# Rescheduling the early layernorm units: when x tiles are loaded, measured and split during the adjacency front phase

A Trainium2 kernel in raw Bass, reviewed for correctness before it was run.

## The reference

~~~python
import numpy as np
import jax
import jax.numpy as jnp
def _softmax(x, axis=-1):
    return jax.nn.softmax(x, axis=axis)
def _gelu(x):
    return jax.nn.gelu(x, approximate=True)
def _silu(x):
    return jax.nn.silu(x)
def _sigmoid(x):
    return jax.nn.sigmoid(x)
def _layernorm(x, axis=-1, eps=1e-05):
    m = jnp.mean(x, axis=axis, keepdims=True)
    v = jnp.var(x, axis=axis, keepdims=True)
    return (x - m) / jnp.sqrt(v + eps)
def _scatter_add(tgt, idx, src, axis=0):
    return tgt.at[idx].add(src)
def _segment_sum(src, seg, n):
    return jax.ops.segment_sum(src, seg, n)
kernel_name = 'mk_adj_preln_d1_adj_r2_3937d6'
def setup_inputs(seed: int=0):
    np.random.seed(seed)
    _w = jnp.asarray
    def _rec_inputs():
        import jax
        import jax.numpy as jnp
        _gk = jax.random.key(seed)
        x = 7.22e-05 + 1 * jax.random.normal(jax.random.fold_in(_gk, 1), (8, 2048, 128), jnp.float32)
        _a = jax.random.bernoulli(jax.random.fold_in(_gk, 2), 0.000976562, (2048, 2048))
        _a = jnp.logical_or(_a, jnp.swapaxes(_a, -1, -2))
        _a = jnp.logical_or(_a, jnp.eye(2048, dtype=bool))
        _af = _a.astype(jnp.float32)
        _af = _af * jax.random.uniform(jax.random.fold_in(_gk, 3), (2048, 2048), jnp.float32, 0.05, 0.119748)
        adj = _af
        return (x, adj)
    x, adj = _rec_inputs()
    def _L0_gnn_setup():
        import jax, jax.numpy as jnp
        import numpy as np
        B, N, F_IN, F_OUT = (8, 2048, 128, 128)
        key = jax.random.key(seed)
        k1, k2, k3 = jax.random.split(key, 3)
        H = jax.random.normal(k1, (B, N, F_IN), dtype=jnp.float32)
        W = jax.random.normal(k2, (F_IN, F_OUT), dtype=jnp.float32) * (1.0 / np.sqrt(F_IN))
        A = jax.random.normal(k3, (N, N), dtype=jnp.float32) * (1.414 * np.sqrt(2.0 / (N + N)))
        return {'H': H, 'W': W, 'A': A}
    _L0_gnn_all = _L0_gnn_setup()
    _L0_gnn_in = {k: v for k, v in _L0_gnn_all.items() if k in ('W',)}
    del _L0_gnn_all
    return {'x': x, 'adj': adj, 'L0_gnn_W': _L0_gnn_in['W']}
def reference(x, adj, L0_gnn_W):
    import jax
    import jax.numpy as jnp
    def _L0_gnn_ref(H, W, A):
        import jax, jax.numpy as jnp
        import numpy as np
        B, N, F_IN, F_OUT = (8, 2048, 128, 128)
        HW = jnp.einsum('bnf,fo->bno', H, W)
        A_norm = jax.nn.relu((A + A.T) * 0.5)
        D = jnp.sum(A_norm, axis=1)
        D_safe = jnp.where(D > 0, D, 1.0)
        d_inv_sqrt = jnp.where(D > 0, D_safe ** (-0.5), 0.0)
        DAD = d_inv_sqrt[:, None] * A_norm * d_inv_sqrt[None, :]
        L_norm = jnp.eye(N, dtype=H.dtype) - DAD
        out = jnp.einsum('nm,bmo->bno', L_norm, HW)
        return jax.nn.relu(out)
    h = jnp.maximum(_layernorm(x, axis=-1), 0.0)
    x = x + _L0_gnn_ref(h, L0_gnn_W, adj)
    return x
_drawn_inputs = setup_inputs
def setup_inputs(seed=0):
    import zlib
    import numpy as np
    out = dict(_drawn_inputs(seed))
    spreads = {}
    factors = {}
    for name, (base, spread) in spreads.items():
        noise = np.random.default_rng([zlib.crc32(name.encode()), seed]).standard_normal(out[name].shape)
        drawn = base * np.exp(spread * noise) if base else spread * noise
        out[name] = jnp.asarray(drawn.astype(out[name].dtype))
    for name, factor in factors.items():
        out[name] = (out[name] * factor).astype(out[name].dtype)
    return out
~~~

## The kernel before

This version passed the check below.

~~~python
from contextlib import ExitStack
import concourse.bass as bass
from concourse import mybir
from concourse.alu_op_type import AluOpType as ALU
F32 = mybir.dt.float32
F16 = mybir.dt.float16
U32 = mybir.dt.uint32
ACT = mybir.ActivationFunctionType
AX_X = mybir.AxisListType.X
P = 128
GRP = 4
WIDE = GRP * P
EPS = 1e-5
H_SCALE = 2.0 ** 10
W_SCALE = 2.0 ** 10
G_SCALE = 2.0 ** -18
DVE_MIRRORS = (1, 3)
LN_BATCH = 2
LN_SLOTS = 4
LN_OPS = 7
SPARES = 2
LEAD = 6
PAIR = 2
W_AT = (3, 5)
ACCS = 6
XN = 2
SUMS = 3
def gnn_layer(nc, x, adj, w, out):
    B, N, F = x.shape
    T = N // P
    G = T // GRP
    QUARTERS = B // PAIR
    UNITS = T // PAIR
    STAGES = QUARTERS * G
    TILES = STAGES * PAIR
    STEPS = G * T
    assert (QUARTERS, F, w.shape[1]) == (4, P, P)
    steps = [(0, 0), (0, 1), (1, 1), (0, 2), (1, 2), (0, 3), (1, 3), (2, 3), (2, 2), (3, 3)]
    pairs = [s for s, (i, j) in enumerate(steps) if i < j]
    done = {p: min(p + 1, len(steps) - 1) for p in pairs}
    mirrors_at = {s: [p for p in pairs if done[p] == s] for s in range(len(steps))}
    FRONT = len(steps)
    x_step = [0, 0, 1, 2, 9, 9, 9, 9]
    stat_slot = [-9,-9,-8,-7,-1, -1, 0, 0]
    h_slot = [-7, -6, -5, -5, 0, 2, 4, 6]
    h_slot += [16 + 6 * k for k in range(UNITS)] + [68 + 6 * k for k in range(2 * UNITS)]
    stat_slot += [h_slot[UNITS + k - k % LN_BATCH] - 8 + k % LN_BATCH for k in range(3 * UNITS)]
    h_at, stat_at = {}, {}
    for u in range(QUARTERS * UNITS):
        h_at.setdefault(h_slot[u], []).append(u)
        stat_at.setdefault(stat_slot[u], []).append(u)
    assert [u for slot in sorted(h_at) for u in h_at[slot]] == list(range(QUARTERS * UNITS))
    assert [u for slot in sorted(stat_at) for u in stat_at[slot]] == list(range(QUARTERS * UNITS))
    x_v = x.rearrange("(h b) (u i p) f -> h u i p b f", b=PAIR, i=PAIR, p=P)
    x_rows = x.rearrange("b (g i p) f -> b g p i f", i=GRP, p=P)
    out_rows = out.rearrange("b (g i p) f -> b g p i f", i=GRP, p=P)
    adj_v = adj.rearrange("(i k p) m -> i p k m", k=GRP, p=P)
    with ExitStack() as ctx:
        def sb(name, shape, dt=F32):
            return ctx.enter_context(nc.sbuf_tensor(name, shape, dt))
        def sem(name):
            return ctx.enter_context(nc.semaphore(name))
        S = sb("S", [P, T, N])
        L16 = S[:].bitcast(F16)
        hbuf = sb("hbuf", [P, QUARTERS * UNITS, 2, WIDE], F16)
        spare = sb("spare", [P, SPARES, WIDE], F16)
        xn = sb("xn", [P, XN, WIDE])
        g16 = sb("g16", [P, 2, 2, WIDE], F16)
        res = sb("res", [P, 2, WIDE])
        sums = sb("sums", [P, SUMS, WIDE])
        dsv = sb("dsv", [P, 2, WIDE])
        ident = sb("ident", [P, P])
        w16 = sb("w16", [P, 2, P], F16)
        svec = sb("svec", [P, P])
        stats = sb("stats", [P, 2, GRP, 6])
        mv = sb("mv", [P, LN_SLOTS, GRP, 2])
        lnt = sb("lnt", [P, 2, 4, LN_BATCH * GRP])
        mhalf = sb("mhalf", [P, LN_BATCH * GRP])
        dsafe = sb("dsafe", [P, T])
        dpos = sb("dpos", [P, T])
        dneg = sb("dneg", [P, T])
        dminus = sb("dminus", [P, T])
        gmax = sb("gmax", [P, 4])
        ones, w_abs, w_raw, w_inv = (res[:, 0, i * P:(i + 1) * P] for i in range(4))
        w_sum, w_sb = (res[:, 1, i * P:(i + 1) * P] for i in range(2))
        deg = xn[:, 0, 0:4 * T].rearrange("p (i t) -> p i t", i=4)
        deg_part = xn[:, 1, 0:T * G].rearrange("p (t c) -> p t c", t=T)
        ps = ctx.enter_context(nc.psum_tensor("ps", [P, 8, WIDE], F32))
        def x_buf(u, b0=0, b1=GRP):
            home = hbuf[:, u + 2 * UNITS if u < 2 * UNITS else u].rearrange("p c w -> p (c w)").bitcast(F32)
            return home[:, b0 * P:b1 * P]
        def xn_buf(u, b0=0, b1=GRP):
            return x_buf(u, b0, b1) if u < 2 * UNITS else xn[:, u % XN, b0 * P:b1 * P]
        def l_hi(t):
            if t < SPARES:
                return spare[:, t, :]
            g, mt = (t - SPARES) // T, (t - SPARES) % T
            return L16[:, mt, (2 * g + 1) * WIDE:(2 * g + 2) * WIDE]
        def l_lo(t):
            return L16[:, t % T, 2 * (t // T) * WIDE:(2 * (t // T) + 1) * WIDE]
        def s_piece(t):
            return S[:, t % T, (t // T) * WIDE:(t // T + 1) * WIDE]
        adj_in = [[sem(f"adj_in{i}_{j}") for j in range(G)] for i in range(G)]
        w_in = sem("w_in")
        x_in = [sem(f"x_in{u}") for u in range(2 * UNITS)]
        x2_in = [sem(f"x2_in{s}") for s in range(4)]
        sums_in = [sem(f"sums_in{s}") for s in range(SUMS)]
        out_done = [sem(f"out_done{s}") for s in range(SUMS)]
        ident_zero = sem("ident_zero")
        ident_ready = sem("ident_ready")
        w_chain = sem("w_chain")
        w_summed = sem("w_summed")
        a_turned = sem("a_turned")
        a_added = sem("a_added")
        s_ready = sem("s_ready")
        m_turned = sem("m_turned")
        m_taken_act = sem("m_taken_act")
        m_taken_dve = sem("m_taken_dve")
        deg_chain = sem("deg_chain")
        deg_safe = sem("deg_safe")
        deg_root = sem("deg_root")
        max_ready = sem("max_ready")
        max_turned = sem("max_turned")
        d_ready = sem("d_ready")
        stats_raw = sem("stats_raw")
        stats_ready = sem("stats_ready")
        ln_chain = sem("ln_chain")
        xn_ready = sem("xn_ready")
        h_hi_ready = sem("h_hi_ready")
        h_lo_ready = sem("h_lo_ready")
        s_diag = sem("s_diag")
        l_hi_ready = sem("l_hi_ready")
        l_lo_ready = sem("l_lo_ready")
        acc_done = sem("acc_done")
        g_hi_ready = sem("g_hi_ready")
        g_lo_ready = sem("g_lo_ready")
        prod_done = sem("prod_done")
        prod_taken = sem("prod_taken")
        dsv_ready = sem("dsv_ready")
        sum_ready = sem("sum_ready")
        def wait_x(eng, u):
            if u < 2 * UNITS:
                eng.wait_ge(x_in[u], 16 * PAIR)
            else:
                eng.wait_ge(x2_in[u % 4], 16 * PAIR * ((u - 2 * UNITS) // 4 + 1))
        block = ctx.enter_context(nc.Block())
        @block.sync
        def _(sp):
            def load_x(u):
                done = x_in[u] if u < 2 * UNITS else x2_in[u % 4]
                for i in range(PAIR):
                    sp.dma_start(x_buf(u, PAIR * i, PAIR * (i + 1)).rearrange("p (b f) -> p b f", b=PAIR),
                                 x_v[u // UNITS, u % UNITS, i]).then_inc(done, 16)
            def load_sums(e):
                s, b = e // PAIR, e % PAIR
                sp.dma_start(sums[:, e % SUMS, :].rearrange("p (i f) -> p i f", i=GRP),
                             x_rows[PAIR * (s // G) + b, s % G]).then_inc(sums_in[e % SUMS], 16)
            def store_sums(e):
                s, b = e // PAIR, e % PAIR
                sp.wait_ge(sum_ready, e + 1)
                sp.dma_start(out_rows[PAIR * (s // G) + b, s % G],
                             sums[:, e % SUMS, :].rearrange("p (i f) -> p i f", i=GRP)).then_inc(out_done[e % SUMS], 16)
            def load_adj(i, j):
                sp.dma_start(S[:, GRP * i:GRP * (i + 1), j * WIDE:(j + 1) * WIDE],
                             adj_v[i][:, :, j * WIDE:(j + 1) * WIDE]).then_inc(adj_in[i][j], 16)
            sp.dma_start(w_raw, w).then_inc(w_in, 16)
            for s, (i, j) in enumerate(steps):
                load_adj(i, j)
                if i < j:
                    load_adj(j, i)
                for u in range(UNITS):
                    if x_step[u] == s:
                        load_x(u)
            for u in range(UNITS, 2 * UNITS):
                load_x(u)
            for e in range(SUMS):
                load_sums(e)
            def reload_x(k):
                sp.wait_ge(h_hi_ready, k + 1)
                sp.wait_ge(h_lo_ready, k + 1)
                if k >= 4:
                    sp.wait_ge(x2_in[k % 4], 16 * PAIR * (k // 4))
                load_x(2 * UNITS + k)
            for k in range(UNITS):
                reload_x(k)
            for e in range(TILES):
                for k in range(UNITS, 2 * UNITS):
                    if h_slot[k] // T == e / PAIR:
                        reload_x(k)
                store_sums(e)
                if e + SUMS < TILES:
                    sp.wait_ge(out_done[e % SUMS], 16 * (e // SUMS + 1))
                    load_sums(e + SUMS)
            for s in range(SUMS):
                sp.wait_ge(out_done[s], 16 * ((TILES - 1 - s) // SUMS + 1))
        @block.gpsimd
        def _(pool):
            nc.gpsimd.memset(ident[:], 0.0).then_inc(ident_zero, 1)
            nc.gpsimd.memset(mhalf[:], -0.5).then_inc(ident_zero, 1)
            pool.wait_ge(ident_zero, 2)
            nc.gpsimd.affine_select(out=ident[:], in_=ident[:], compare_op=ALU.not_equal, fill=1.0, base=0,
                                    pattern=[[-1, P]], channel_multiplier=1).then_inc(ident_ready, 1)
            def normalise(first):
                k = first // LN_BATCH
                slot = first % LN_SLOTS
                neg_mean, v, y, t = (lnt[:, k % 2, i, :] for i in range(4))
                mean, var = (mv[:, slot:slot + LN_BATCH, :, i].rearrange("p u b -> p (u b)") for i in range(2))
                at = LN_OPS * k
                pool.wait_ge(stats_ready, first + LN_BATCH)
                nc.gpsimd.tensor_scalar(v, var, 1.0, EPS, ALU.mult, ALU.add).then_inc(ln_chain, 1)
                nc.gpsimd.tensor_scalar(neg_mean, mean, -1.0, 0.0, ALU.mult, ALU.add).then_inc(ln_chain, 1)
                pool.wait_ge(ln_chain, at + 1)
                nc.gpsimd.tensor_tensor(y, v, mhalf[:], ALU.pow).then_inc(ln_chain, 1)
                pool.wait_ge(ln_chain, at + 3)
                nc.gpsimd.tensor_tensor(t, v, y, ALU.mult).then_inc(ln_chain, 1)
                pool.wait_ge(ln_chain, at + 4)
                nc.gpsimd.tensor_tensor(t, t, y, ALU.mult).then_inc(ln_chain, 1)
                pool.wait_ge(ln_chain, at + 5)
                nc.gpsimd.tensor_scalar(t, t, -0.5 * H_SCALE, 1.5 * H_SCALE, ALU.mult, ALU.add).then_inc(ln_chain, 1)
                pool.wait_ge(ln_chain, at + 6)
                nc.gpsimd.tensor_tensor(y, y, t, ALU.mult).then_inc(ln_chain, 1)
                pool.wait_ge(ln_chain, at + 7)
                for u in range(first, first + LN_BATCH):
                    if u >= 2 * UNITS + XN:
                        pool.wait_ge(h_lo_ready, u - XN + 1)
                    for b in range(GRP):
                        c = (u - first) * GRP + b
                        last = nc.gpsimd.tensor_scalar(xn_buf(u, b, b + 1), x_buf(u, b, b + 1), neg_mean[:, c:c + 1],
                                                       y[:, c:c + 1], ALU.add, ALU.mult)
                    last.then_inc(xn_ready, 1)
            def scale_rows(s):
                if s >= 2:
                    pool.wait_ge(prod_taken, PAIR * (s - 1))
                g = s % G
                nc.gpsimd.tensor_tensor(
                    dsv[:, s % 2, :].rearrange("p (i f) -> p i f", i=GRP),
                    svec[:].unsqueeze(1).to_broadcast([P, GRP, P]),
                    dpos[:, GRP * g:GRP * (g + 1)].unsqueeze(2).to_broadcast([P, GRP, P]),
                    ALU.mult).then_inc(dsv_ready, 1)
            def add_x(e):
                pool.wait_ge(prod_taken, e + 1)
                pool.wait_ge(sums_in[e % SUMS], 16 * (e // SUMS + 1))
                nc.gpsimd.tensor_tensor(sums[:, e % SUMS, :], res[:, e % 2, :], sums[:, e % SUMS, :],
                                        ALU.add).then_inc(sum_ready, 1)
            for u in range(0, UNITS, LN_BATCH):
                normalise(u)
            pool.wait_ge(d_ready, 2)
            for s in range(2):
                scale_rows(s)
            for tau in range(T * STAGES):
                for u in stat_at.get(tau - 1, []):
                    if u > UNITS and u % LN_BATCH == LN_BATCH - 1:
                        normalise(u - LN_BATCH + 1)
                s = tau // T
                if s and tau % T in W_AT:
                    add_x(PAIR * (s - 1) + W_AT.index(tau % T))
                    if tau % T == W_AT[-1] and s + 1 < STAGES:
                        scale_rows(s + 1)
            for b in range(PAIR):
                add_x(TILES - PAIR + b)
        @block.scalar
        def _(act):
            act.wait_ge(ident_ready, 1)
            nc.scalar.activation(gmax[:, 3:4], ident[:, 0:1], ACT.Sqrt)
            def relu_s(s, k):
                i, j = steps[s]
                n = GRP * j + k
                act.wait_ge(a_added, GRP * s + k + 1)
                piece = S[:, n, i * WIDE:(i + 1) * WIDE]
                nc.scalar.activation(piece, piece, ACT.Relu, accum_out=deg_part[:, n, i:i + 1]).then_inc(s_ready, 1)
            def take_mirror(s, k):
                i, j = steps[s]
                r = GRP * i + k
                act.wait_ge(m_turned, GRP * pairs.index(s) + k + 1)
                nc.scalar.activation(S[:, r, j * WIDE:(j + 1) * WIDE], ps[:, 4 + k, :], ACT.Copy,
                                     accum_out=deg_part[:, r, j:j + 1]).then_inc(m_taken_act, 1)
            def split_h_hi(u):
                act.wait_ge(xn_ready, u + 1)
                nc.scalar.activation(hbuf[:, u, 0, :], xn_buf(u), ACT.Relu).then_inc(h_hi_ready, 1)
            def split_l_hi(t):
                if t >= SPARES:
                    act.wait_ge(l_lo_ready, t - SPARES + 1)
                g, mt = t // T, t % T
                if mt // GRP == g:
                    act.wait_ge(s_diag, mt + 1)
                nc.scalar.activation(l_hi(t), s_piece(t), ACT.Copy, scale=dneg[:, mt:mt + 1]).then_inc(l_hi_ready, 1)
            def split_g_hi(e):
                act.wait_ge(acc_done, e + 1)
                if e >= 2:
                    act.wait_ge(prod_done, e - 1)
                nc.scalar.activation(g16[:, e % 2, 0, :], ps[:, e % ACCS, :], ACT.Copy,
                                     scale=G_SCALE).then_inc(g_hi_ready, 1)
            for s in range(len(steps)):
                for k in range(GRP):
                    relu_s(s, k)
                    for p in mirrors_at[s]:
                        if k not in DVE_MIRRORS:
                            take_mirror(p, k)
                for u in h_at.get(s - FRONT, []):
                    split_h_hi(u)
            act.wait_ge(deg_safe, 1)
            nc.scalar.activation(deg[:, 1, :], dsafe[:], ACT.Sqrt).then_inc(deg_root, 1)
            act.wait_ge(d_ready, 1)
            for t in range(LEAD):
                split_l_hi(t)
            for tau in range(T * STAGES):
                s = tau // T
                if s and tau % T < PAIR:
                    split_g_hi(PAIR * (s - 1) + tau % T)
                if tau + LEAD < STEPS:
                    split_l_hi(tau + LEAD)
                for u in h_at.get(tau, []):
                    split_h_hi(u)
            for b in range(PAIR):
                split_g_hi(TILES - PAIR + b)
        @block.vector
        def _(dve):
            def statistics(u):
                wait_x(dve, u)
                if u >= LN_SLOTS:
                    dve.wait_ge(xn_ready, u - LN_SLOTS + 1)
                for b in range(GRP):
                    nc.vector.bn_stats(stats[:, u % 2, b, :], x_buf(u, b, b + 1)).then_inc(stats_raw, 1)
                for b in range(GRP):
                    dve.wait_ge(stats_raw, GRP * u + b + 1)
                    last = nc.vector.bn_aggr(mv[:, u % LN_SLOTS, b, :], stats[:, u % 2, b, :])
                last.then_inc(stats_ready, 1)
            def split_h_lo(u):
                dve.wait_ge(h_hi_ready, u + 1)
                nc.vector.scalar_tensor_tensor(hbuf[:, u, 1, :], xn_buf(u), 0.0, hbuf[:, u, 0, :], ALU.max,
                                               ALU.subtract).then_inc(h_lo_ready, 1)
            def add_transposed(s, k):
                i, j = steps[s]
                dve.wait_ge(a_turned, GRP * s + (k + 1 if i < j else GRP))
                piece = S[:, GRP * j + k, i * WIDE:(i + 1) * WIDE]
                nc.vector.tensor_tensor(piece, ps[:, k, :], piece, ALU.add).then_inc(a_added, 1)
            def take_mirror(s, k):
                i, j = steps[s]
                r = GRP * i + k
                dve.wait_ge(m_turned, GRP * pairs.index(s) + k + 1)
                nc.vector.tensor_scalar(S[:, r, j * WIDE:(j + 1) * WIDE], ps[:, 4 + k, :], 0.0, None, ALU.max, ALU.add,
                                        accum_out=deg_part[:, r, j:j + 1]).then_inc(m_taken_dve, 1)
            def take_diag(mt):
                d = S[:, mt, mt * P:(mt + 1) * P]
                nc.vector.scalar_tensor_tensor(d, ident[:], dminus[:, mt:mt + 1], d, ALU.mult, ALU.add).then_inc(s_diag, 1)
            def split_l_lo(t):
                dve.wait_ge(l_hi_ready, t + 1)
                nc.vector.scalar_tensor_tensor(l_lo(t), s_piece(t), dneg[:, t % T:t % T + 1], l_hi(t), ALU.mult,
                                               ALU.subtract).then_inc(l_lo_ready, 1)
            def split_g_lo(e):
                dve.wait_ge(g_hi_ready, e + 1)
                nc.vector.scalar_tensor_tensor(g16[:, e % 2, 1, :], ps[:, e % ACCS, :], G_SCALE, g16[:, e % 2, 0, :],
                                               ALU.mult, ALU.subtract).then_inc(g_lo_ready, 1)
            def take_product(e):
                dve.wait_ge(prod_done, e + 1)
                dve.wait_ge(dsv_ready, e // PAIR + 1)
                if e >= 2:
                    dve.wait_ge(sum_ready, e - 1)
                nc.vector.scalar_tensor_tensor(res[:, e % 2, :], ps[:, 6 + e % 2, :], 0.0, dsv[:, e // PAIR % 2, :],
                                               ALU.max, ALU.mult).then_inc(prod_taken, 1)
            nc.vector.memset(ones, 1.0).then_inc(w_chain, 1)
            dve.wait_ge(w_in, 16)
            nc.vector.scalar_tensor_tensor(w_abs, w_raw, -1.0, w_raw, ALU.mult, ALU.max).then_inc(w_chain, 1)
            dve.wait_ge(w_summed, 1)
            nc.vector.tensor_scalar(w_sum, ps[:, 6, 0:P], 1e-30, None, ALU.max).then_inc(w_chain, 1)
            dve.wait_ge(w_chain, 3)
            nc.vector.tensor_scalar(w_sum.bitcast(U32), w_sum.bitcast(U32), 0x7F800000, None,
                                    ALU.bitwise_and).then_inc(w_chain, 1)
            dve.wait_ge(w_chain, 4)
            nc.vector.reciprocal(w_inv, w_sum).then_inc(w_chain, 1)
            nc.vector.tensor_scalar(svec[:], w_sum, 1.0 / (H_SCALE * W_SCALE * G_SCALE), None, ALU.mult)
            dve.wait_ge(w_chain, 5)
            nc.vector.scalar_tensor_tensor(w_sb, w_raw, W_SCALE, w_inv, ALU.mult, ALU.mult).then_inc(w_chain, 1)
            dve.wait_ge(w_chain, 6)
            nc.vector.tensor_copy(w16[:, 0, :], w_sb).then_inc(w_chain, 1)
            dve.wait_ge(w_chain, 7)
            nc.vector.tensor_tensor(w16[:, 1, :], w_sb, w16[:, 0, :], ALU.subtract).then_inc(w_chain, 1)
            for s in range(len(steps)):
                for k in range(GRP):
                    add_transposed(s, k)
                for p in mirrors_at[s]:
                    for k in DVE_MIRRORS:
                        take_mirror(p, k)
                for u in stat_at.get(s - FRONT, []):
                    statistics(u)
                for u in h_at.get(s - 1 - FRONT, []):
                    split_h_lo(u)
            D, root, y, t = (deg[:, i, :] for i in range(4))
            top, scale, unscale = (gmax[:, i:i + 1] for i in range(3))
            dve.wait_ge(s_ready, GRP * len(steps))
            dve.wait_ge(m_taken_act, (GRP - len(DVE_MIRRORS)) * len(pairs))
            dve.wait_ge(m_taken_dve, len(DVE_MIRRORS) * len(pairs))
            nc.vector.reduce_sum(D, deg_part, AX_X).then_inc(deg_chain, 1)
            dve.wait_ge(deg_chain, 1)
            nc.vector.scalar_tensor_tensor(dsafe[:], D, 0.0, D, ALU.is_le, ALU.add).then_inc(deg_safe, 1)
            dve.wait_ge(deg_safe, 1)
            nc.vector.reduce_max(top, dsafe[:], AX_X).then_inc(max_ready, 1)
            nc.vector.tensor_scalar(dminus[:], dsafe[:], -1.0, None, ALU.mult).then_inc(deg_chain, 1)
            dve.wait_ge(deg_root, 1)
            nc.vector.reciprocal(y, root).then_inc(deg_chain, 1)
            dve.wait_ge(deg_chain, 3)
            nc.vector.tensor_tensor(t, dsafe[:], y, ALU.mult).then_inc(deg_chain, 1)
            dve.wait_ge(max_turned, 1)
            nc.vector.reduce_max(top, ps[:, 4, 0:P], AX_X).then_inc(deg_chain, 1)
            dve.wait_ge(deg_chain, 4)
            nc.vector.tensor_tensor(t, t, y, ALU.mult).then_inc(deg_chain, 1)
            dve.wait_ge(deg_chain, 5)
            nc.vector.tensor_scalar(unscale.bitcast(U32), top.bitcast(U32), 1, 0x7F800000, ALU.logical_shift_right,
                                    ALU.bitwise_and).then_inc(deg_chain, 1)
            dve.wait_ge(deg_chain, 6)
            nc.vector.tensor_scalar(t, t, -0.5, 1.5, ALU.mult, ALU.add).then_inc(deg_chain, 1)
            dve.wait_ge(deg_chain, 7)
            nc.vector.reciprocal(scale, unscale).then_inc(deg_chain, 1)
            dve.wait_ge(deg_chain, 8)
            nc.vector.tensor_tensor(y, y, t, ALU.mult).then_inc(deg_chain, 1)
            take_diag(0)
            dve.wait_ge(deg_chain, 10)
            nc.vector.tensor_scalar(dneg[:], y, scale, -2.0 ** (13 - 64), ALU.mult, ALU.mult).then_inc(d_ready, 1)
            nc.vector.tensor_scalar(dpos[:], y, unscale, 2.0 ** (64 - 13), ALU.mult, ALU.mult).then_inc(d_ready, 1)
            dve.wait_ge(d_ready, 1)
            for tau in range(T * STAGES):
                s = tau // T
                if tau == 0:
                    for t in range(LEAD):
                        take_diag(t + 1)
                        split_l_lo(t)
                if s and tau % T < PAIR:
                    split_g_lo(PAIR * (s - 1) + tau % T)
                if tau + LEAD < STEPS:
                    split_l_lo(tau + LEAD)
                if s and tau % T in W_AT:
                    take_product(PAIR * (s - 1) + W_AT.index(tau % T))
                for u in h_at.get(tau, []):
                    split_h_lo(u)
                if tau < T - LEAD - 1:
                    take_diag(tau + LEAD + 1)
                for u in stat_at.get(tau, []):
                    statistics(u)
            for b in range(PAIR):
                split_g_lo(TILES - PAIR + b)
                take_product(TILES - PAIR + b)
        @block.tensor
        def _(pe):
            pe.wait_ge(w_chain, 2)
            nc.tensor.matmul(ps[:, 6, 0:P], ones, w_abs, start=True, stop=True).then_inc(w_summed, 1)
            pe.wait_ge(ident_ready, 1)
            def turn_adj(s, k):
                i, j = steps[s]
                n = GRP * j + k
                if s:
                    pe.wait_ge(a_added, GRP * (s - 1) + k + 1)
                for q in range(GRP):
                    last = nc.tensor.transpose(ps[:, k, q * P:(q + 1) * P], S[:, GRP * i + q, n * P:(n + 1) * P], ident[:])
                last.then_inc(a_turned, 1)
            def turn_mirror(s, k):
                i, j = steps[s]
                r, p = GRP * i + k, pairs.index(s)
                if p:
                    if k in DVE_MIRRORS:
                        pe.wait_ge(m_taken_dve, len(DVE_MIRRORS) * (p - 1) + DVE_MIRRORS.index(k) + 1)
                    else:
                        by_act = [q for q in range(GRP) if q not in DVE_MIRRORS]
                        pe.wait_ge(m_taken_act, len(by_act) * (p - 1) + by_act.index(k) + 1)
                for q in range(GRP):
                    last = nc.tensor.transpose(ps[:, 4 + k, q * P:(q + 1) * P], S[:, GRP * j + q, r * P:(r + 1) * P], ident[:])
                last.then_inc(m_turned, 1)
            for s, (i, j) in enumerate(steps):
                pe.wait_ge(adj_in[i][j], 16)
                if i < j:
                    pe.wait_ge(adj_in[j][i], 16)
                for k in range(GRP):
                    turn_adj(s, k)
                for p in mirrors_at[s]:
                    pe.wait_ge(s_ready, GRP * (p + 1))
                    for k in range(GRP):
                        turn_mirror(p, k)
            pe.wait_ge(max_ready, 1)
            nc.tensor.transpose(ps[:, 4, 0:P], gmax[:, 0:1].to_broadcast([P, P]), ident[:]).then_inc(max_turned, 1)
            def products(s, mt, blocks):
                g = s % G
                u, t = s // G * UNITS + mt // PAIR, g * T + mt
                for b in blocks:
                    e = PAIR * s + b
                    if mt == 0 and e >= ACCS:
                        pe.wait_ge(g_lo_ready, e - ACCS + 1)
                    acc, at = ps[:, e % ACCS, :], (mt % PAIR * PAIR + b) * P
                    h_hi, h_lo = (hbuf[:, u, i, at:at + P] for i in range(2))
                    nc.tensor.matmul(acc, h_hi, l_hi(t), start=(mt == 0), stop=False)
                    nc.tensor.matmul(acc, h_hi, l_lo(t), start=False, stop=False)
                    last = nc.tensor.matmul(acc, h_lo, l_hi(t), start=False, stop=(mt == T - 1))
                    if mt == T - 1:
                        last.then_inc(acc_done, 1)
            def multiply_w(e):
                pe.wait_ge(g_lo_ready, e + 1)
                if e == 0:
                    pe.wait_ge(w_chain, 8)
                if e >= 2:
                    pe.wait_ge(prod_taken, e - 1)
                for i in range(GRP):
                    acc, cols = ps[:, 6 + e % 2, i * P:(i + 1) * P], slice(i * P, (i + 1) * P)
                    nc.tensor.matmul(acc, g16[:, e % 2, 0, cols], w16[:, 0, :], start=True, stop=False)
                    nc.tensor.matmul(acc, g16[:, e % 2, 0, cols], w16[:, 1, :], start=False, stop=False)
                    last = nc.tensor.matmul(acc, g16[:, e % 2, 1, cols], w16[:, 0, :], start=False, stop=True)
                last.then_inc(prod_done, 1)
            for s in range(STAGES - 1):
                for mt in range(T):
                    if s < G:
                        pe.wait_ge(l_lo_ready, s * T + mt + 1)
                    if s % G == 0 and mt % PAIR == 0:
                        pe.wait_ge(h_lo_ready, s // G * UNITS + mt // PAIR + 1)
                    products(s, mt, range(PAIR))
                    if s and mt in W_AT:
                        multiply_w(PAIR * (s - 1) + W_AT.index(mt))
            for b in range(PAIR):
                for mt in range(T):
                    products(STAGES - 1, mt, [b])
                    if b == 0 and mt in W_AT:
                        multiply_w(TILES - 2 * PAIR + W_AT.index(mt))
                    if b == 1 and mt == W_AT[-1]:
                        multiply_w(TILES - PAIR)
            multiply_w(TILES - 1)
_INS = ["x", "adj", "L0_gnn_W"]
def kernel(**inputs):
    import numpy as _np
    import concourse.bacc as _bacc
    from concourse import mybir as _mybir
    from concourse.bass_utils import run_bass_kernel_spmd as _run
    nc = _bacc.Bacc("TRN2", target_bir_lowering=False, num_devices=1, dynamic_dma_scratch_size=1024)
    arrays, args = {}, []
    for name in _INS:
        a = _np.ascontiguousarray(inputs[name])
        arrays[f"in_{name}_dram"] = a
        args.append(nc.dram_tensor(f"in_{name}_dram", a.shape, _mybir.dt.from_np(a.dtype), kind="ExternalInput").ap())
    x = arrays["in_x_dram"]
    out = nc.dram_tensor("out_0_dram", x.shape, _mybir.dt.from_np(x.dtype), kind="ExternalOutput").ap()
    gnn_layer(nc, *args, out)
    r = _run(nc, [arrays], core_ids=[0])
    return r.results[0]["out_0_dram"]
~~~

## The change

The change moves layernorm units 4 and 5 earlier. Their x tiles load between adjacency blocks instead of after all of them, their statistics run at front steps 5 and 6, and their fp16 splits are placed at slot -1, the end of the front phase. The aim is to fill idle front-phase time on the DMA queues, GpSimd, ScalarE and VectorE. The main loop then starts with fewer splits left to do, and the tensor engine should wait less for `hbuf`.

~~~diff
--- before.py
+++ after.py
@@ -39,11 +39,11 @@
     pairs = [s for s, (i, j) in enumerate(steps) if i < j]
     done = {p: min(p + 1, len(steps) - 1) for p in pairs}
     mirrors_at = {s: [p for p in pairs if done[p] == s] for s in range(len(steps))}
     FRONT = len(steps)
-    x_step = [0, 0, 1, 2, 9, 9, 9, 9]
-    stat_slot = [-9,-9,-8,-7,-1, -1, 0, 0]
-    h_slot = [-7, -6, -5, -5, 0, 2, 4, 6]
+    x_step = [0, 0, 1, 2, 4, 5, 8, 9]
+    stat_slot = [-9, -9, -8, -7, -5, -4, 0, 0]
+    h_slot = [-7, -6, -5, -5, -1, -1, 4, 6]
     h_slot += [16 + 6 * k for k in range(UNITS)] + [68 + 6 * k for k in range(2 * UNITS)]
     stat_slot += [h_slot[UNITS + k - k % LN_BATCH] - 8 + k % LN_BATCH for k in range(3 * UNITS)]
     h_at, stat_at = {}, {}
     for u in range(QUARTERS * UNITS):
~~~

## The check

The check is the build for the chip, then a run in the instruction-level simulator with its race detector on. The run must end, and the outputs must be finite and agree with the reference within bounds. The ways it can end:

A. it passes
B. a data race: two accesses to the same memory (SBUF, PSUM or DRAM) that nothing orders, a PSUM bank conflict among them
C. a semaphore race: a wait that different increments can meet, or an increment or clear that is not ordered with a wait and can change what the wait sees
D. deadlock or hang: instructions wait on each other for ever, whether the build finds the cycle, the simulator stops, or the run times out
E. NaN or inf turns up in an output or on the way
F. wrong values: finite, but they differ from the reference by more than the check allows
G. a read of memory that was never written or still holds another tile's data, or an access out of bounds
H. the build refuses the kernel: no space, an operand or instruction that the hardware rules do not allow, or a check of the builder such as low-precision accumulation
I. the chip stops the program with an error

## The review, before the run

Only three tables change, so the question is whether every consumer of a slot number still visits every unit.

**Build-time asserts.** `h_at` in sorted order gives -7:[0], -6:[1], -5:[2,3], -1:[4,5], 4:[6], 6:[7], 16:[8] and so on. `stat_at` is also in order. Both asserts pass, but they check only order, not that each engine reaches each slot.

**x loads.** `load_x(4)` and `load_x(5)` now follow the adjacency loads of steps 4 and 5. Each has its own `x_in[u]`, and `wait_x` waits for 32. The homes are `hbuf[20]` and `hbuf[21]`, which nothing else uses that early. Safe.

**Statistics.** Slots -5 and -4 map to DVE steps 5 and 6. `statistics(4)` and `statistics(5)` wait for `xn_ready` of 1 and 2, which GpSimd posts after `stats_ready` reaches 2 at step 1. Reuse of `mv` is therefore ordered. `stats[:, u % 2]` is reused on one engine, with the `stats_raw` waits of `statistics(u - 1)` in between, as before. Safe.

**normalise(4).** It waits for `stats_ready` of 6, met after DVE step 6. The `ln_chain` counts do not change. Safe.

**split_h_hi.** ACT uses `h_at.get(s - FRONT, [])`, which covers slots -10 to -1. Units 4 and 5 run at s = 9 and write `hbuf[:, 4, 0]` and `hbuf[:, 5, 0]`. Safe.

**split_h_lo: the least trusted place.** DVE uses `for u in h_at.get(s - 1 - FRONT, [])`, one step later than ACT. With s from 0 to 9 this covers slots -11 to -2. Slot -1 would need s = 10, which does not exist.

The main loop uses `h_at.get(tau, [])` from tau = 0, so it misses slot -1 too. The old table used -5 and then 0, so the hole was never hit. Now `split_h_lo(4)` and `split_h_lo(5)` are never emitted. Nothing else writes `hbuf[:, 4, 1, :]` or `hbuf[:, 5, 1, :]`: the x homes of units 0 to 15 are `hbuf[16..31]`, and later units land at `hbuf[u]` with u of at least 16.

**What PE does.** `h_lo_ready` is a plain count, so PE cannot tell which unit raised it.
- After the front phase the count is 4.
- `split_h_lo(6)` at tau 4 makes it 5, and `split_h_lo(7)` at tau 6 makes it 6.
- At s = 0, mt = 8, PE needs `0 + 4 + 1 = 5`. Unit 6 satisfies that wait, and `l_lo_ready` of 9 comes from tau 2.
- PE then issues `nc.tensor.matmul(acc, h_lo, l_hi(t), ...)` with `h_lo` from `hbuf[:, 4, 1]`, which was never written. The simulator fills such bytes with NaN, so the operand `h_lo` of this matmul holds NaN.

**What would follow if the run went on.** At mt = 12, PE needs 7. The seventh increment is `split_h_lo(8)` at tau 16. Before it, DVE runs `split_g_lo(0)`, which waits for `g_hi_ready`. ACT's `split_g_hi(0)` waits for `acc_done`, which PE raises only at mt = 15. That is a closed cycle of PE, ACT and DVE. It lies behind the unwritten read, since mt = 8 and mt = 10 run first.

**Side effects checked.** `reload_x(4)` is released by unit 6's increment, but it also waits for `h_hi_ready` of 5. The only remaining late reader of `hbuf[20]` is therefore finished, and there is no race. `h_lo_ready` is raised by DVE alone, in order, so there is no semaphore race. The change moves no PSUM access, shape, dtype or allocation.

The first fault in execution order is the read of never-written `hbuf` low halves. It could be reported as NaN on the way, or as the later deadlock if the simulator lets NaN flow through the matmul.

Chances: A 1%, B 2%, C 1%, D 28%, E 25%, F 1%, G 41%, H 1%, I 0%.
Forecast: G

## The result

The version read memory that it had not written, or went out of bounds.

~~~text
RuntimeError: Attempt to read data for sbuf tensor hbuf (id: 7) accessed memory that's uninitialized
~~~

## The repair

A later version passed the same check. Against the failing version:

~~~diff
--- before.py
+++ after.py
@@ -21,6 +21,7 @@
 SPARES = 2
 LEAD = 6
 PAIR = 2
+IDLE_TURNS = 7
 W_AT = (3, 5)
 ACCS = 6
 XN = 2
@@ -40,9 +41,9 @@
     done = {p: min(p + 1, len(steps) - 1) for p in pairs}
     mirrors_at = {s: [p for p in pairs if done[p] == s] for s in range(len(steps))}
     FRONT = len(steps)
-    x_step = [0, 0, 1, 2, 4, 5, 8, 9]
-    stat_slot = [-9, -9, -8, -7, -5, -4, 0, 0]
-    h_slot = [-7, -6, -5, -5, -1, -1, 4, 6]
+    x_step = [0, 0, 1, 1, 2, 2, 3, 4]
+    stat_slot = [-9, -9, -8, -8, -7, -7, -6, -5]
+    h_slot = [-7, -6, -5, -5, -4, -4, 0, 0]
     h_slot += [16 + 6 * k for k in range(UNITS)] + [68 + 6 * k for k in range(2 * UNITS)]
     stat_slot += [h_slot[UNITS + k - k % LN_BATCH] - 8 + k % LN_BATCH for k in range(3 * UNITS)]
     h_at, stat_at = {}, {}
@@ -474,8 +475,15 @@
                     pe.wait_ge(s_ready, GRP * (p + 1))
                     for k in range(GRP):
                         turn_mirror(p, k)
+            def keep_busy(bank):
+                for i in range(IDLE_TURNS):
+                    nc.tensor.matmul(ps[:, bank, :], hbuf[:, 0, 0, 0:P], hbuf[:, 0, 0, :], start=True, stop=True)
+            pe.wait_ge(a_added, GRP * len(steps))
+            pe.wait_ge(h_hi_ready, 1)
+            keep_busy(0)
             pe.wait_ge(max_ready, 1)
             nc.tensor.transpose(ps[:, 4, 0:P], gmax[:, 0:1].to_broadcast([P, P]), ident[:]).then_inc(max_turned, 1)
+            keep_busy(5)
             def products(s, mt, blocks):
                 g = s % G
                 u, t = s // G * UNITS + mt // PAIR, g * T + mt
~~~

## Which parts matter

Each of these was run through the same check:

- only the part of the repair at lines 24 to 24 (from `W_AT = (3, 5)`) of the failing version: read memory that it had not written, or went out of bounds, as before
- only the part of the repair at lines 43 to 45 (from `x_step = [0, 0, 1, 2, 4, 5, 8, 9]`) of the failing version: passed the check

## Why

The fault is the value -1 in `h_slot = [-7, -6, -5, -5, -1, -1, 4, 6]`, together with two loops that map slots to steps differently. In the front phase the ScalarE block walks `h_at.get(s - FRONT, [])`. With FRONT = 10 and s from 0 to 9 this covers slots -10 to -1. The VectorE block walks `h_at.get(s - 1 - FRONT, [])`, which covers slots -11 to -2. The main loops on both engines start at tau = 0. Slot -1 of `h_at` is therefore visited by ScalarE and by no VectorE loop.

ScalarE emits `split_h_hi(4)` and `split_h_hi(5)`, while VectorE never emits `split_h_lo(4)` or `split_h_lo(5)`. No other line writes `hbuf[:, 4, 1, :]` or `hbuf[:, 5, 1, :]`. The x homes of the first 16 units are `hbuf[16]` to `hbuf[31]`, and later units write only their own index.

The semaphore does not stop the reader, because `h_lo_ready` counts splits and does not name units. The front phase leaves it at 4, from units 0 to 3. `split_h_lo(6)` at tau 4 makes it 5. In stage 0 at mt = 8 the tensor engine waits for `s // G * UNITS + mt // PAIR + 1`, which is 5, and unit 6 satisfies it. `products` then takes u = 4. Its first two matmuls read `h_hi` and are sound. The third, `nc.tensor.matmul(acc, h_lo, l_hi(t), ...)`, reads the unwritten half. This agrees with the message, which names `hbuf` and says "uninitialized". The message names no instruction or unit, so that step comes from the code.

Had the read been let through, the code shows a hang behind it (not run). At mt = 12 the tensor engine needs a count of 7, and only 6 exist. In VectorE's code `split_g_lo(0)` stands before `split_h_lo(8)`, which would post the seventh, and waits for `g_hi_ready`. ScalarE's `split_g_hi(0)` waits for `acc_done`, which the tensor engine posts at mt = 15, after the wait it is stuck on.

The repair's three tables are what cure it. Run alone, they passed. The new `h_slot` puts units 4 and 5 at -4, which VectorE visits at s = 7, and units 6 and 7 at 0, which the main loop visits at tau 0. No unit sits at -1, so every low half is written, and the count again matches the unit. This is a real cure for these tables. VectorE's loops still skip slot -1 of `h_at`, so a later table could fall into the same hole.

`IDLE_TURNS = 7` alone left the failure as before; nothing in the failing version uses it. The `keep_busy` lines were not run by themselves. They are not needed, since the tables pass without them, and they write no `hbuf` bytes.

The runs do not separate the three tables. By the code, the new `h_slot` with the failing `stat_slot` would hang (not run): at tau 0 VectorE reaches `split_h_lo(6)` before `statistics(6)` and `statistics(7)`, and that split waits, through ScalarE and GpSimd, for both of them. Keeping the failing tables and emitting the slot -1 low splits after VectorE's front loop should also fill the hole (not run).

## On a chip

By the code it would do harm: with no check on unwritten bytes, the matmul would take whatever `hbuf[:, 4, 1]` held, and the tensor engine would then wait at mt = 12 for a seventh `h_lo_ready` that cannot come. The Trainium skill's "Debugging Trainium Hangs" lists an unsatisfiable set of semaphore waits as one source of kernel hangs; no chip run is shown.

## The review in hindsight

The review found the fault and chose the right letter. The deciding step was to count both ranges instead of trusting the asserts: "With s from 0 to 9 this covers slots -11 to -2. Slot -1 would need s = 10, which does not exist." It had already noted that the asserts "check only order, not that each engine reaches each slot".

The second good step was seeing that `h_lo_ready` is "a plain count", so unit 6's increment opens the wait meant for unit 4. That places the unwritten read at mt = 8, ahead of the deadlock at mt = 12, and so decides between a bad read and a hang.

One point stayed loose. It allowed that the fault "could be reported as NaN on the way" and gave that 25%, and a hang 28%, with no line of code to choose between those reports and an uninitialised-read report. The run settled it: the simulator named the read itself.

## What to carry to other kernels

When one schedule table drives several engines, write out the range of slots that each engine's loops visit, offsets included, and check every new value against every range. An assert on the table's order does not show that each entry is emitted on each engine. A counting semaphore does not show which item was finished: if one producer step is dropped, a later one can satisfy its wait and let the reader into unwritten memory.
